# A change to a kernel

A Trainium2 kernel in raw Bass. Each change is traced through the code before it is run; then its result is given, and at the end why.

## The inputs

From the reference program:

~~~python
kernel_name = 'mk_adaln_ffn_d4_seqx_r4_10a50d'
~~~

The reference program's inputs, by name, type and shape:

~~~text
x: float32 [8, 256, 512]
cond_2048: float32 [8, 512]
L0_cond_Wq: float32 [16, 256, 16]
L0_cond_Wk: float32 [16, 256, 16]
L0_cond_Wv: float32 [16, 256, 16]
L0_cond_Wo: float32 [256, 256]
L0_ffn_Wg: float32 [512, 8]
L0_ffn_W1: float32 [8, 512, 704]
L0_ffn_W3: float32 [8, 512, 704]
L0_ffn_W2: float32 [8, 704, 512]
L0_ffn_sw1: float32 [512, 704]
L0_ffn_sw3: float32 [512, 704]
L0_ffn_sw2: float32 [704, 512]
L1_cond_W_ih: float32 [512, 1536]
L1_cond_W_hh: float32 [512, 1536]
L1_cond_b_ih: float32 [1536]
L1_cond_b_hh: float32 [1536]
L1_ffn_W_base: float32 [512, 512]
L1_ffn_b_base: float32 [512]
L1_ffn_router_W: float32 [8, 512]
L1_ffn_A: float32 [8, 16, 512]
L1_ffn_Bw: float32 [8, 512, 16]
L2_cond_coupling: float32 [512, 512]
L2_cond_bias: float32 [512]
L2_ffn_W_up: float32 [2048, 512]
L2_ffn_b_up: float32 [2048]
L2_ffn_W_down: float32 [256, 2048]
L2_ffn_b_down: float32 [256]
L2_ffn_W_q: float32 [1024, 256]
L2_ffn_keys: float32 [8, 64, 2, 64]
L2_ffn_down_embed: float32 [4096, 256]
L2_ffn_up_embed: float32 [4096, 512]
L3_cond_Wq: float32 [256, 256]
L3_cond_Wo: float32 [256, 256]
L3_ffn_A: float32 [8, 64, 512]
L3_ffn_B: float32 [8, 512, 64]
L3_ffn_Wr: float32 [8, 512]
L3_ffn_br: float32 [8]
~~~

## The kernel

This version passes the check below. Parts that the changes do not touch are left out, as marked.

~~~python
import concourse.bass as bass
from concourse import mybir
from contextlib import ExitStack, contextmanager
import numpy as np
F32=mybir.dt.float32; F16=mybir.dt.float16; U32=mybir.dt.uint32
ALU=mybir.AluOpType; ACT=mybir.ActivationFunctionType; AX=mybir.AxisListType
NB, NT, KC = 8, 256, 4
DT=0.01; S=1024.0; SW=64.0; US=1.0/(S*SW)
@contextmanager
def cleared(nc, sems):
    yield
    nc.clear_and_free_semaphores(sems)
    nc.all_engine_barrier()
def phase_semaphores(nc, stack):
    own=[]
    stack.enter_context(cleared(nc,own))
    def sem(name):
        own.append(nc.alloc_semaphore(name=name))
        return own[-1]
# ... lines 20 to 26 left out
def looped(e, first, end): return e.bass.Fori(first,end,engines=bass.OrderedEngineSet([e.engine]),hint_back_edge=True)
IND=bass.IndirectOffsetOnAxis
class NS: pass
def consts(nc, K):
    sb=K.sb
    K.ident=sb('ident',[128,128]); K.tri=sb('tri',[128,128]); K.ones=sb('ones',[128,128]); K.iota8=sb('iota8',[128,8])
    s=K.sem('s_consts')
    with nc.Block() as b:
        @b.gpsimd
        def _(e):
            G=nc.gpsimd
            G.memset(K.ident[:],0.0).then_inc(s,1)
            G.memset(K.tri[:],1.0).then_inc(s,1)
            G.memset(K.ones[:],1.0).then_inc(s,1)
            G.iota(K.iota8[:],pattern=[[1,8]],base=0,channel_multiplier=0,allow_small_or_imprecise_dtypes=True).then_inc(s,1)
# ... lines 42 to 48 stand in the diff
        NP=4
        x=side.rearrange('p (i n) -> p i n',n=512); wqk=sb('a_wqk',[128,2,2,64]); wv=sb('a_wv',[128,2,16]); wor=sb('a_wor',[128,16,256]); wos=sb('a_wos',[128,256]); pc=sb('a_pc',[128,4])
        cm=sb('a_cm',[128,4,512]); CB=sb('a_CB',[128,512]); warm=sb('a_warm',[128,8])
        QA=sb('a_QA',[128,2,512]); KA=sb('a_KA',[128,2,512]); QM=sb('a_QM',[128,512]); V4=sb('a_V4',[128,2,4,2,64]); NM=sb('a_NM',[128,4,128])
# ... lines 53 to 69 stand in the diff
                else: e.wait_ge(s_z,3)
                e.dma_start(RS[0:32,n%2],CS[32:64,n%2]).then_inc(s_rs[n%2],16)
                e.dma_start(RS[64:96,n%2],CS[96:128,n%2]).then_inc(s_rs[n%2],16)
        def evicted(e,n):
            if n>0:
                for hh in range(2): e.wait_ge(s_oc[hh],n)
        @b_.tensor
        def _(e):
            def proj(n):
                e.wait_ge(s_xp[n],16)
                if n>=1: e.wait_ge(s_qk,2*n); e.wait_ge(s_mx,8*n)
                evicted(e,4*(n-2))
                for t in range(2):
                    dst=(psP,psX[0])[t]
                    for d in range(2):
# ... lines 85 to 97 stand in the diff
                    o=hh*64; u=n*8+qc*2+hh
                    if u>=2: e.wait_ge(s_mx,u-1)
                    T.matmul(psX[hh][:,:],QA[o:o+34,n%2,qc*128:(qc+1)*128],KA[o:o+34,n%2,:],start=True,stop=True).then_inc(s_X,1)
            def turn_max(n):
                e.wait_ge(s_mx,n*8+8)
                if n>=1: e.wait_ge(s_qm,n)
                for qc in range(4):
                    i=T.transpose(psN[:,qc*128:(qc+1)*128],NM[:,qc,:],K.ident[:])
                i.then_inc(s_nt,1)
            def scores(n,kc):
                if kc==0: e.wait_ge(s_qm,n+1); evicted(e,4*(n-1))
                for hh in range(2):
                    o=hh*64; u=n*8+kc*2+hh
                    if u>=2: e.wait_ge(s_e,u-1)
                    T.matmul(psE[hh][:,:],KA[o:o+34,n%2,kc*128:(kc+1)*128],QM[o:o+34,:],start=True,stop=True).then_inc(s_L,1)
# ... lines 113 to 120 left out
            def outputs(n):
                e.wait_ge(s_ct,n+1); e.wait_ge(s_e,8*min(n+2,NP)); e.wait_ge(s_mx,8*min(n+3,NP))
                for step in range(4):
                    bank=(psE,psX)[step%2]
                    for hh in range(2):
                        o=hh*64
                        if step>=2: e.wait_ge(s_oc[hh],4*n+step-1)
                        if step<2:
                            for i in range(2):
                                sc=step*2+i
                                j=T.matmul(bank[hh][:,i*256:(i+1)*256],CT[o:o+16,n%2,sc*128:(sc+1)*128],wos[o:o+16,:],start=True,stop=True)
                        else: j=T.matmul(bank[hh][:,:],wos[o:o+16,(step-2)*128:(step-1)*128],CT[o:o+16,n%2,:],start=True,stop=True)
# ... lines 133 to 142 stand in the diff
                if more: scan(n+1,0)
                scores(n,1)
                if more: scan(n+1,1)
                context(n,0)
                scores(n,2)
                if more: scan(n+1,2)
                context(n,1)
# ... lines 150 to 156 stand in the diff
        def copy_out(e,op,n,hh,step):
            e.wait_ge(s_o[hh],4*n+step+1)
            b=2*n+hh; src=((psE,psX)[step%2])[hh]
            if step<2: op(C0T[:,2*step:2*step+2,b*256:(b+1)*256],src[:,:].rearrange('p (h t) -> p h t',h=2)).then_inc(s_oc[hh],1)
            else: op(C0N[:,b*2+step-2,:],src[:,:]).then_inc(s_oc[hh],1)
        @b_.scalar
        def _(e):
            A.activation(warm[:],K.iota8[:],ACT.Exp)
            def evac_v(n):
                e.wait_ge(s_vt,n+1)
                if n>=2: e.wait_ge(s_c,(n-2)*4+4)
                else: e.wait_ge(s_z,3)
                A.activation(V4[:,n%2,:,:,0:16],psV[:,0:128].rearrange('p (k h v) -> p k h v',k=4,h=2),ACT.Copy).then_inc(s_v4,1)
            def exps(n,kc):
                for hh in range(2):
                    e.wait_ge(s_L,n*8+kc*2+hh+1)
                    if n>=1: e.wait_ge(s_c,(n-1)*4+kc+1)
                    A.activation(PT[:,kc,hh,:],psE[hh][:,:],ACT.Exp).then_inc(s_e,1)
            def evac_c(n):
                e.wait_ge(s_c,n*4+4)
                if n>=2: e.wait_ge(s_ct,n-1); e.wait_ge(s_rs[n%2],n//2*32)
                A.activation(CS[:,n%2,:],psC[:,:],ACT.Copy).then_inc(s_cs,1)
            act=lambda o,i: A.activation(o,i,ACT.Copy)
            evac_v(0)
            for n in range(NP):
                more=n+1<NP
                if n>=1: evac_c(n-1)
                exps(n,0)
                if more: evac_v(n+1)
                for kc in range(1,4): exps(n,kc)
                if n>=1:
                    for step in range(4): copy_out(e,act,n-1,0,step)
            evac_c(NP-1)
            for step in range(4): copy_out(e,act,NP-1,0,step)
        @b_.gpsimd
# ... lines 192 to 197 stand in the diff
                    for hh in range(2): e.wait_ge(s_o[hh],4*(n-1))
                G.tensor_tensor(CT[:,n%2,:],CS[:,n%2,:],RV[:],ALU.mult).then_inc(s_ct,1)
        @b_.vector
        def _(e):
            V.memset(NM[:],0.0).then_inc(s_z,1)
            e.wait_ge(s_w,48); e.wait_ge(s_z,3); e.wait_ge(s_cm,32)
            def rows_q(n):
                e.wait_ge(s_p,2*n+1)
                V.tensor_scalar(QA[:,n%2,:],psP[:,:],pc[:,3:4],pc[:,2:3],ALU.add,ALU.mult).then_inc(s_qk,1)
            def rows_k(n):
                if n>=1: e.wait_ge(s_qk,n*2)
                V.tensor_scalar(CB[:],cm[:,n,:],pc[:,0:1],pc[:,1:2],ALU.mult,ALU.add).then_inc(s_m,1)
                e.wait_ge(s_m,n+1); e.wait_ge(s_p,2*n+2)
                if n>=2: e.wait_ge(s_L,(n-2)*8+8)
                V.scalar_tensor_tensor(KA[:,n%2,:],psX[0][:,:],pc[:,3:4],CB[:],ALU.add,ALU.mult).then_inc(s_qk,1)
            def maximum(n,qc):
                for hh in range(2):
                    e.wait_ge(s_X,n*8+qc*2+hh+1)
                    if n>=1 and qc==0: e.wait_ge(s_nt,n)
                    V.tensor_reduce(NM[:,qc,hh*64+32:hh*64+33],psX[hh][:,:],AX.X,ALU.max,negate=True).then_inc(s_mx,1)
            def rows_m(n):
                e.wait_ge(s_nt,n+1); e.wait_ge(s_qk,n*2+2)
                if n>=1: e.wait_ge(s_L,n*8)
                V.tensor_tensor(QM[:],psN[:,:],QA[:,n%2,:],ALU.add).then_inc(s_qm,1)
            def recip(n):
# ... lines 223 to 226 left out
                V.tensor_tensor(RV[:],RS[:,n%2,:],cm[:,n,:],ALU.mult).then_inc(s_rv,1)
            cp=lambda o,i: V.tensor_copy(o,i)
            rows_q(0); rows_k(0)
            for qc in range(4): maximum(0,qc)
            for n in range(NP):
# ... lines 232 to 246 stand in the diff
            for step in range(4): copy_out(e,cp,NP-1,1,step)
H=704
def bc(ap,shape): return ap.to_broadcast(shape)
def route(nc, ch, e, K, L, r, s_d, s_exp):
    V=nc.vector; n=L.shape[1]
    up=lambda a: bc(a[:].unsqueeze(2),[128,n,8])
    io=bc(K.iota8[:].unsqueeze(1),[128,n,8])
    ch.step(V.tensor_reduce(r.mx[:],L,AX.X,ALU.max))
    ch.step(V.tensor_tensor(r.d[:],L,up(r.mx),ALU.subtract))
    r.n_d=ch.n
    V.tensor_scalar(r.m[:],r.d[:],0.0,-8.0,ALU.is_ge,ALU.mult).then_inc(s_d,1)
    e.wait_ge(s_d,1)
    ch.step(V.tensor_tensor(r.m[:],r.m[:],io,ALU.add))
    ch.step(V.tensor_reduce(r.idx[:],r.m[:],AX.X,ALU.min))
    ch.step(V.tensor_scalar(r.idx[:],r.idx[:],8.0,None,ALU.add))
    ch.step(V.tensor_tensor(r.oh[:],io,up(r.idx),ALU.is_equal))
    e.wait_ge(s_exp,1)
    ch.step(V.tensor_reduce(r.gate[:],r.ex[:],AX.X,ALU.add))
    ch.step(V.reciprocal(r.gate[:],r.gate[:]))
def route_bufs(sb,t,n):
    r=NS(); r.mx=sb(t+'_mx',[128,n]); r.d=sb(t+'_d',[128,n,8]); r.m=sb(t+'_m',[128,n,8]); r.idx=sb(t+'_idx',[128,n]); r.oh=sb(t+'_oh',[128,n,8]); r.ex=sb(t+'_ex',[128,n,8]); r.gate=sb(t+'_gate',[128,n])
    return r
def moe0(nc, K, XT, s_res, C0T, C0N, side, wm, s_gw, wih_d, wg_d, w13_d, w2a_d, w2b_d, sw13_d, sw2a_d, sw2b_d, xd, oe):
    CAP=256
    with ExitStack() as c:
        sb=lambda n,s,d=F32: c.enter_context(nc.sbuf_tensor(n,s,d)); sem=K.sem
        wg=sb('m_wg',[128,4,8]); w13=[wm[:,0:8*H].rearrange('p (d n) -> p d n',d=4),side[:,0:8*H].rearrange('p (d n) -> p d n',d=4)]; w2=[sb(f'm_w2{i}',[128,6,512]) for i in range(2)]
        lg=sb('m_lg',[8,2048]); r=route_bufs(sb,'m',16)
        pos=sb('m_pos',[128,16,8]); ps1=sb('m_place',[128,16]); keep=sb('m_keep',[128,16]); gk=sb('m_gk',[128,16]); fl=sb('m_fl',[128,16]); sc=sb('m_sc',[128,16],U32); ga=sb('m_ga',[128,16],U32)
        zero=wm[:,8*H:8*H+512]; xr=sb('m_xr',[128,2,512]); XdT=side[:,5632:6656].rearrange('p (d n) -> p d n',d=4); sA=side[:,6656:7680].rearrange('p (s n) -> p s n',s=2); hT=sb('m_hT',[128,6,512]); ob=[side[:,7680:8192],sb('m_ob1',[128,512])[:]]
        ps=[c.enter_context(nc.psum_tensor(f'm_ps{i}',[128,512],F32)) for i in range(8)]
        s_w=sem('m_w'); s_wt=[sem(f'm_wt{i}') for i in range(2)]; s_l=sem('m_l'); s_lc=sem('m_lc'); s_lt=sem('m_lt'); s_ch=sem('m_ch'); s_d=sem('m_d'); s_exp=sem('m_exp')
# ... lines 279 to 281 left out
        V=nc.vector; A=nc.scalar; T=nc.tensor
# ... lines 283 to 286 left out
        def _(e):
# ... lines 288 to 309 left out
        def _(e):
            e.wait_ge(s_zf,16)
            e.wait_ge(s_idx,2)
            for i in range(16):
                e.indirect_dma_start(xd,IND(sc[:,i:i+1],0),C0N[:,i,:],None,bounds_check=2047,oob_is_err=False).then_inc(s_sc,16)
            e.wait_ge(s_sc,256)
            with looped(e,0,8) as ex:
                e.wait_ge(s_xt, ex)
                e.dma_start(xr[:],xd.rearrange('(r s p) n -> r p s n',p=128,s=2)[ex]).then_inc(s_xr,16)
            e.wait_ge(s_oe,256)
            for i in range(16):
                e.indirect_dma_start(C0N[:,i,:],None,oe,IND(ga[:,i:i+1],0),bounds_check=2047,oob_is_err=False).then_inc(s_g[i],16)
        @b_.tensor
        def _(e):
# ... lines 324 to 343 left out
            def shared(k):
                up(lambda d:C0T[:,d,bass.ds(k*512,512)],1,k*6,512)
                e.wait_ge(s_h, k*6+6)
                for dc in range(4):
                    dst=ps[4+dc%2]
# ... lines 349 to 393 left out
        def _(e):
# ... lines 395 to 429 left out
        def _(e):
# ... lines 431 to 462 left out
            for g in range(16):
                e.wait_ge(s_gt,g+1)
                dst=XT[:,:,g*128:(g+1)*128]
                V.tensor_tensor(dst,dst,ps[g%4][:,:].rearrange('p (d n) -> p d n',d=4),ALU.add).then_inc(s_gc,1)
def gates(nc, K, XT, GRZ, HQ, wih, s_gw, whi, wlo, chi, clo, bhn, whh_d, bih_d, bhh_d, wT_d):
    with ExitStack() as c:
        sb=lambda n,s,d=F32: c.enter_context(nc.sbuf_tensor(n,s,d)); sem=phase_semaphores(nc,c)
        V=nc.vector; A=nc.scalar; T=nc.tensor
        wc=sb('g_wc',[128,4,512]); bgi=sb('g_bgi',[128,12]); bhh=sb('g_bhh',[128,12])
        ps=[c.enter_context(nc.psum_tensor(f'w_ps{i}',[128,512],F32)) for i in range(8)]
        s_w=sem('w_in'); s_wc=sem('w_chunk'); s_gi=sem('w_gi'); s_gc=sem('w_gc'); s_sp=sem('w_split'); s_b=sem('w_bias')
# ... lines 474 to 476 left out
        def _(e):
            e.dma_start(bgi[:],bih_d).then_inc(s_w,16)
            e.dma_start(bhh[:],bhh_d).then_inc(s_w,16)
            for i in range(4):
                if i>0: e.wait_ge(s_sp,i*3)
                e.dma_start(wc[:],whh_d[:,:,i*512:(i+1)*512] if i<3 else wT_d).then_inc(s_wc,16)
        @b_.tensor
        def _(e):
            e.wait_ge(s_gw,16)
            with looped(e,0,4) as k:
                for m in range(12):
                    bank=m%4
                    if m<4: e.wait_ge(s_gc, k*12)
                    else: e.wait_ge(s_gc, k*12+m-3)
                    for d in range(4):
                        i=T.matmul(ps[bank][:,:],wih[:,d,m*128:(m+1)*128],XT[:,d,bass.ds(k*512,512)],start=d==0,stop=d==3)
                    i.then_inc(s_gi,1)
        @b_.scalar
        def _(e):
            e.wait_ge(s_b,2)
            with looped(e,0,4) as k:
                for m in range(12):
                    dst=GRZ[:,m,bass.ds(k*2,2),:] if m<8 else HQ[:,m-8,bass.ds(k*2,2),:]
                    e.wait_ge(s_gi, k*12+m+1)
                    A.activation(dst.rearrange('p b t -> p (b t)'),ps[m%4][:,:],ACT.Identity,bias=bgi[:,m:m+1]).then_inc(s_gc,1)
        @b_.vector
        def _(e):
            e.wait_ge(s_w,32)
            V.tensor_tensor(bgi[:,0:8],bgi[:,0:8],bhh[:,0:8],ALU.add).then_inc(s_b,1)
            V.tensor_copy(m4(bhn[:]),bc(bhh[:,8:12].unsqueeze(2),[128,4,8])).then_inc(s_b,1)
            for i in range(4):
                hi=whi[:,:,i*512:(i+1)*512] if i<3 else chi[:]
                lo=wlo[:,:,i*512:(i+1)*512] if i<3 else clo[:]
                e.wait_ge(s_wc,i*16+16)
                V.tensor_scalar(hi,wc[:],SW,None,ALU.mult).then_inc(s_sp,1)
                e.wait_ge(s_sp,i*3+1)
                V.scalar_tensor_tensor(wc[:],wc[:],SW,hi,ALU.mult,ALU.subtract).then_inc(s_sp,1)
                e.wait_ge(s_sp,i*3+2)
                V.tensor_scalar(lo,wc[:],S,None,ALU.mult).then_inc(s_sp,1)
# ... lines 516 to 518 left out
def scan(nc, K, XT, GRZ, HQ, wm, whi, wlo, chi, clo, bhn, cond_d, bias_d, wb_d, bb_d, ar_d, bw_d, wup, wdn, wup_d, wdn_d, s_pw):
    with ExitStack() as c:
        sb=lambda n,s,d=F32: c.enter_context(nc.sbuf_tensor(n,s,d)); sem=phase_semaphores(nc,c)
        V=nc.vector; G=nc.gpsimd; A=nc.scalar; T=nc.tensor
        c0=sb('s_c0',[128,32]); warm=sb('s_warm',[128,32])
# ... lines 524 to 546 left out
        hh=h*EPS/6
# ... lines 548 to 551 left out
        def _(e):
            e.dma_start(c0[:],cond_d).then_inc(s_c,16)
            e.dma_start(bi[:],bias_d).then_inc(s_c,16)
            for t,dr in ((ar,ar_d),(wb,wb_d),(bw,bw_d),(bb[:],bb_d)): e.dma_start(t,dr).then_inc(s_lw,16)
            e.wait_ge(g_h,NT)
            e.dma_start(wup,wup_d).then_inc(s_pw,16)
            e.dma_start(wdn,wdn_d).then_inc(s_pw,16)
        @b.tensor
        def _(e):
# ... lines 561 to 577 left out
            def experts(s):
# ... lines 579 to 589 left out
                if 2<=i<10:
                    for u in (2*(i-2),2*(i-2)+1):
                        dc,d=u//4,u%4
# ... lines 593 to 611 left out
        def _(e):
# ... lines 613 to 653 left out
        def _(e):
# ... lines 655 to 670 left out
        def _(e):
# ... lines 672 to 720 left out
            def experts(s,part):
# ... lines 722 to 728 left out
                    at['mk']=ch.did(V.scalar_tensor_tensor(mk[:],psh[:,128:136],mx[:,0:1],io[:],ALU.is_ge,ALU.mult))
# ... lines 730 to 735 left out
                elif i in (12,13):
                    dc=2*(i-12)+part
# ... lines 738 to 843 left out
def retrieve_experts(nc, K, XT, HQ, wm, mem, s_pw, rows_d, bup_d, bdn_d, wqr_d, keys_d, de_d, ue_d):
    with ExitStack() as c:
        sb=lambda n,s,d=F32: c.enter_context(nc.sbuf_tensor(n,s,d)); sem=phase_semaphores(nc,c)
        V=nc.vector; A=nc.scalar; T=nc.tensor; G=nc.gpsimd
# ... lines 848 to 864 left out
        bank=lambda n: c.enter_context(nc.psum_tensor(n,[128,512],F32))
        psu=[bank('p_up0'),bank('p_up1')]; psd=bank('p_dn'); pss=[[bank(f'p_sim{i}{j}') for j in range(2)] for i in range(2)]; psq=bank('p_pq')
        psz=[psu[0],psu[1],psd]; pst=pss[0]; psw=[psu,pss[1]]; pso=[psd,psq]
        s_w=sem('p_w'); s_kw=sem('p_keys'); s_kb=sem('p_kbd'); s_io=sem('p_iota'); s_m=sem('p_mm'); s_mc=sem('p_mc')
# ... lines 869 to 873 left out
        def _(e):
# ... lines 875 to 904 left out
        def _(e):
            G.iota(ior[:],pattern=[[1,128]],base=0,channel_multiplier=0,allow_small_or_imprecise_dtypes=True).then_inc(s_io,1)
            G.iota(iop[:],pattern=[[1,1]],base=0,channel_multiplier=1,allow_small_or_imprecise_dtypes=True).then_inc(s_io,1)
        @b_.tensor
        def _(e):
# ... lines 910 to 1007 left out
        def _(e):
            def hidden(s,m):
                n=s*8+m//2
                if m%2==0: e.wait_ge(s_u,n+1)
                if m==0 and s>=1: e.wait_ge(s_h,s)
                A.activation(U[:,m,:],psu[n%2][:,(m%2)*256:(m%2+1)*256],ACT.Silu,bias=bup[:,m:m+1]).then_inc(s_uc,1)
# ... lines 1014 to 1063 left out
        def _(e):
# ... lines 1065 to 1130 left out
            def product(n):
                i,q=n//4,n%4
                e.wait_ge(s_t,n+1)
                if q==0: ch.after(at['A1'])
                V.tensor_tensor(A1[:,q*16:(q+1)*16,:],pst[n%2][:,:].rearrange('p (j c) -> p j c',c=32),A1[:,q*16:(q+1)*16,:],ALU.mult).then_inc(s_pr,1)
# ... lines 1136 to 1153 left out
            def result(i):
                e.wait_ge(s_o,i+1)
                x=XT[:,:,i*128:(i+1)*128]
                V.tensor_tensor(x,x,pso[i%2][:,:].rearrange('p (d n) -> p d n',d=4),ALU.add).then_inc(s_x,1)
# ... lines 1158 to 1177 left out
            weights_hot(1)
            pairs_hot(7)
            for i in range(NTL):
                for q in range(3): pairs_hot(4*i+8+q)
# ... lines 1182 to 1209 stand in the diff
                    e.dma_start(RC[hh*32:hh*32+32,n%2,:],CS[hh*64+32:hh*64+33,n%2,:].rearrange('p (a b) -> p a b',a=32)).then_inc(s_rs[n%2],16)
                e.wait_ge(s_rc,n+1)
                e.dma_start(rd[n%2],RC[:,n%2,:]).then_inc(s_rd[n%2],16)
                e.wait_ge(s_rd[n%2],n//2*16+16)
# ... lines 1214 to 1230 stand in the diff
                e.wait_ge(s_xn,b+1)
                if n>=1: e.wait_ge(s_qs,n)
                for d in range(2):
                    i=T.matmul(psP[:,:],wq[:,n%4,d,:],xn[:,d,:],start=d==0,stop=d==1)
                i.then_inc(s_p,1)
            def scan(n,qc):
                if qc==0: e.wait_ge(s_qk,n*2+2)
                for hh in range(2):
                    o=hh*64; u=n*8+qc*2+hh
                    if u>=2: e.wait_ge(s_mx,u-1)
                    T.matmul(psX[hh][:,:],QA[o:o+34,n%2,qc*128:(qc+1)*128],KA[o:o+34,n%2,:],start=True,stop=True).then_inc(s_X,1)
            def turn_max(n):
                e.wait_ge(s_mx,n*8+8)
                if n>=1: e.wait_ge(s_qm,n)
                e.wait_ge(s_xn,(n+1)//4+1 if n<NP-1 else 8)
# ... lines 1246 to 1249 left out
            def turn_v(n):
# ... lines 1251 to 1256 left out
                i.then_inc(s_vt,1)
            def scores(n,kc):
                if kc==0: e.wait_ge(s_qm,n+1)
                for hh in range(2):
                    o=hh*64; u=n*8+kc*2+hh
                    if u>=2: e.wait_ge(s_e,u-1)
                    T.matmul(psE[hh][:,:],KA[o:o+34,n%2,kc*128:(kc+1)*128],QM[o:o+34,:],start=True,stop=True).then_inc(s_L,1)
            def context(n,kc):
                e.wait_ge(s_e,n*8+kc*2+2)
                if kc==0:
                    e.wait_ge(s_v4,n+1)
                    if n>=1: e.wait_ge(s_cs,n)
                for hh in range(2):
                    i=T.matmul(psC[hh*64:hh*64+64,:],V4[:,n%2,kc,hh*64:hh*64+64],PT[:,kc,hh,:],start=kc==0,stop=kc==3)
# ... lines 1271 to 1283 stand in the diff
                more=n+1<NP
                if more: proj(n+1)
                turn_max(n)
                if n>=1: context(n-1,3)
                scores(n,0)
                if more: scan(n+1,0)
                scores(n,1)
                if more: scan(n+1,1)
                context(n,0)
                scores(n,2)
                if more: scan(n+1,2); turn_v(n+1)
                context(n,1)
                scores(n,3)
                if n%4==2 and n//4+1<8: turn_x(n//4+1)
                if more: scan(n+1,3)
                context(n,2)
                if n%4==0 and n>=4: outproj(n//4-1)
            context(NP-1,3)
            outproj(7)
# ... lines 1303 to 1309 stand in the diff
                A.activation(xn[:,0,:],psN[:,:],ACT.Copy)
                A.activation(xn[:,1,:],psV[:,:],ACT.Copy).then_inc(s_xn,1)
            def evac_q(n):
                e.wait_ge(s_qk,n*2+2)
                if n>=1: e.wait_ge(s_vt,n)
                A.activation(qs[:],psP[:,:],ACT.Identity,bias=pc[:,3:4]).then_inc(s_qs,1)
            def evac_v(n):
                e.wait_ge(s_vt,n+1)
                if n>=2: e.wait_ge(s_c,(n-2)*4+4)
                A.activation(V4[:,n%2].rearrange('p a n -> p (a n)'),psV[:,:],ACT.Copy).then_inc(s_v4,1)
            def exps(n,kc):
                for hh in range(2):
                    e.wait_ge(s_L,n*8+kc*2+hh+1)
                    if n>=1: e.wait_ge(s_c,(n-1)*4+kc+1)
                    A.activation(PT[:,kc,hh,:],psE[hh][:,:],ACT.Exp).then_inc(s_e,1)
# ... lines 1325 to 1334 left out
            for n in range(NP):
                more=n+1<NP
# ... lines 1337 to 1345 left out
            evac_c(NP-1)
            evac_o(7)
        @b_.gpsimd
        def _(e):
            G.memset(RS[:],1.0).then_inc(s_z,1)
            for n in range(NP):
                e.wait_ge(s_rb[n%2],n//2*32+32)
                if n%4==0 and n>=4: e.wait_ge(s_o,n//4*2)
                G.tensor_tensor(CT[:,n%4,:],CS[:,n%2,:],RS[:,n%2,:],ALU.mult).then_inc(s_ct,1)
# ... lines 1355 to 1362 stand in the diff
                e.wait_ge(s_p,n+1); e.wait_ge(s_m,n//4*2+2)
                V.scalar_tensor_tensor(QA[:,n%2,:],psP[:,:],pc[:,3:4],RB[:],ALU.add,ALU.mult).then_inc(s_qk,1)
            def rows_k(n):
                if n>=2: e.wait_ge(s_L,(n-2)*8+8)
                V.scalar_tensor_tensor(KA[:,n%2,:],psP[:,:],pc[:,3:4],CB[:],ALU.add,ALU.mult).then_inc(s_qk,1)
            def maximum(n,qc):
                for hh in range(2):
                    e.wait_ge(s_X,n*8+qc*2+hh+1)
                    if n>=1 and qc==0: e.wait_ge(s_nt,n)
                    V.tensor_reduce(NM[:,qc,hh*64+32:hh*64+33],psX[hh][:,:],AX.X,ALU.max,negate=True).then_inc(s_mx,1)
            def rows_m(n):
                e.wait_ge(s_nt,n+1); e.wait_ge(s_qk,n*2+2)
                if n>=1: e.wait_ge(s_L,n*8)
                V.tensor_tensor(QM[:],psN[:,:],QA[:,n%2,:],ALU.add).then_inc(s_qm,1)
# ... lines 1377 to 1380 left out
            for qc in range(4): maximum(0,qc)
            for n in range(NP):
                more=n+1<NP
                if more:
# ... lines 1385 to 1387 left out
                if more:
                    rows_k(n+1)
                    for qc in range(4):
                        maximum(n+1,qc)
# ... lines 1392 to 1477 stand in the diff
    with ExitStack() as c:
        K=NS()
        K.sb=lambda n,s,d=F32: c.enter_context(nc.sbuf_tensor(n,s,d))
        K.sem=lambda n: c.enter_context(nc.semaphore(n))
        consts(nc,K)
        XT=K.sb('XT',[128,4,2048]); s_x=K.sem('s_x')
        xd=nc.dram_tensor('expert_rows',[2048,512],F32,kind='Internal').ap()
# ... lines 1485 to 1494 stand in the diff
            with ExitStack() as c2:
# ... lines 1496 to 1502 stand in the diff
                s_pw=c2.enter_context(nc.semaphore('p_weights'))
                with ExitStack() as c3:
                    sb=lambda n,s,d=F32: c3.enter_context(nc.sbuf_tensor(n,s,d))
                    whi=sb('g_whi',[128,4,1536],F16); wlo=sb('g_wlo',[128,4,1536],F16); chi=sb('k_whi',[128,4,512],F16); clo=sb('k_wlo',[128,4,512],F16); bhn=sb('g_bhn',[128,32])
                    gates(nc,K,XT,GRZ,HQ,wm[:].rearrange('p (d n) -> p d n',d=4),s_gw,whi,wlo,chi,clo,bhn,whh,bih,bhh,couplingT)
# ... lines 1508 to 1520 stand in the diff
    w={k:np.asarray(a) for k,a in w.items()}
    x=np.asarray(x); cond=np.asarray(cond_2048)
    rows=lambda a: a.reshape(-1,128,a.shape[-1]).transpose(1,0,2)
    vec=lambda a: a.reshape(-1,128).T
    wqk0=np.zeros((256,2,64),np.float32); pc0=np.zeros((128,4),np.float32)
    for i,n in enumerate('qk'): wqk0[:,i,0:16]=w[f'L0_cond_W{n}'][1]
    for o in (0,64):
        pc0[o:o+16]=[1,0,0.25,0]; pc0[o+32]=[0,1,0,1]; pc0[o+33]=[1e30,-1e30,1,1]
    wq3=np.zeros((256,4,2,64),np.float32)
    wq3[:,:,:,0:32]=w['L3_cond_Wq'].T.reshape(256,4,2,32)
    pc=np.zeros((128,4),np.float32)
    wo3=np.zeros((128,4,256),np.float32); wo3_=w['L3_cond_Wo'].T.reshape(4,2,32,256)
# ... lines 1533 to 1537 left out
    ins=dict(
        x_nat=x.reshape(8,2,128,512).transpose(2,0,1,3).reshape(128,16,512),
        xT=x.transpose(2,0,1).reshape(4,128,2048).transpose(1,0,2),
        cond=cond, cond32=cond.T.reshape(4,128,8).transpose(1,0,2).reshape(128,32),
        wqk0=rows(wqk0.reshape(256,128)).reshape(128,2,2,64), wv0=rows(w['L0_cond_Wv'][1]), pc0=pc0, wo0=w['L0_cond_Wo'].reshape(16,16,256).transpose(1,0,2),
# ... lines 1543 to 1552 left out
        wq=rows(w['L2_ffn_W_q']),
        keys=w['L2_ffn_keys'].transpose(2,0,3,1).reshape(2,4,2,64,64).transpose(2,3,0,1,4).reshape(128,8,64),
        deT=rows(w['L2_ffn_down_embed'].T), ue=rows(w['L2_ffn_up_embed']),
        wq3=wq3.reshape(2,128,4,128).transpose(1,2,0,3), wo3=wo3, pc=pc,
        ar3=rows(np.concatenate([w['L3_ffn_A'].reshape(512,512),w['L3_ffn_Wr']],0).T), br3=w['L3_ffn_br'].reshape(8,1),
        bw3=rows(w['L3_ffn_B'].transpose(0,2,1).reshape(512,512)))
# ... lines 1559 to 1569 left out
~~~

## The check

Each version is built for the chip and then run in the instruction-level simulator with its race detector on. The run must end, and the outputs must be finite and agree with the reference within bounds. A version can fail by a data race, a semaphore race, a deadlock, NaN or inf, wrong values, a read of memory that it has not written, or a refusal by the build. The simulator fills memory that was never written with NaN and refuses most reads of bytes that still belong to an earlier tile.

## Change 1, to the kernel above

~~~diff
--- before.py
+++ after.py
@@ -42,7 +42,7 @@
             e.wait_ge(s,4)
             G.affine_select(out=K.ident[:],in_=K.ident[:],compare_op=ALU.not_equal,fill=1.0,base=0,pattern=[[-1,128]],channel_multiplier=1)
             G.affine_select(out=K.tri[:],in_=K.tri[:],compare_op=ALU.is_ge,fill=0.0,base=0,pattern=[[1,128]],channel_multiplier=-1)
-def attn0(nc, K, C0T, C0N, side, x_nat, wqk_d, wv_d, wo_d, cond_row, pc_d):
+def attn0(nc, K, XT, s_res, C0T, C0N, side, xT_d, x_nat, wqk_d, wv_d, wo_d, cond_row, pc_d):
     with ExitStack() as c:
         sb=lambda n,s,d=F32: c.enter_context(nc.sbuf_tensor(n,s,d)); sem=phase_semaphores(nc,c)
         V=nc.vector; A=nc.scalar; T=nc.tensor; G=nc.gpsimd
@@ -53,17 +53,18 @@
         PT=sb('a_PT',[128,4,2,512]); CS=sb('a_CS',[128,2,512]); RS=sb('a_RS',[128,2,512]); RV=sb('a_RV',[128,512]); CT=sb('a_CT',[128,2,512])
         ps=[c.enter_context(nc.psum_tensor(f'a_ps{i}',[128,512],F32)) for i in range(8)]
         psE=ps[0:2]; psX=ps[2:4]; psP,psC,psN,psV=ps[4:8]
-        s_w=sem('a_w'); s_cm=sem('a_cm'); s_xp=[sem(f'a_x{i}') for i in range(NP)]; s_p=sem('a_p'); s_qk=sem('a_qk'); s_vt=sem('a_vt'); s_v4=sem('a_v4'); s_z=sem('a_z'); s_wos=sem('a_wos'); s_m=sem('a_m')
+        s_w=sem('a_w'); s_cm=sem('a_cm'); s_xp=[sem(f'a_x{i}') for i in range(NP)]; s_p=sem('a_p'); s_qk=sem('a_qk'); s_vt=sem('a_vt'); s_v4=sem('a_v4'); s_z=sem('a_z'); s_wos=sem('a_wos'); s_wr=sem('a_wsum'); s_m=sem('a_m')
         s_X=sem('a_X'); s_mx=sem('a_mx'); s_nt=sem('a_nt'); s_qm=sem('a_qm'); s_L=sem('a_L'); s_e=sem('a_e'); s_c=sem('a_c'); s_cs=sem('a_cs'); s_rs=[sem(f'a_rs{i}') for i in range(2)]; s_rc=sem('a_rc'); s_rv=sem('a_rv'); s_ct=sem('a_ct')
         s_o=[sem(f'a_o{i}') for i in range(2)]; s_oc=[sem(f'a_oc{i}') for i in range(2)]
         b_=c.enter_context(nc.Block())
         @b_.sync
         def _(e):
+            e.dma_start(x[:,0:4],x_nat[:,0:4]).then_inc(s_xp[0],16)
             for t,d in ((wqk[:],wqk_d),(wv[:],wv_d),(pc[:],pc_d)): e.dma_start(t,d).then_inc(s_w,16)
-            e.dma_start(x[:,0:4],x_nat[:,0:4]).then_inc(s_xp[0],16)
             for hh in range(2): e.dma_start(cm[hh*64:hh*64+64],cond_row.rearrange('(n h) s -> h n s',h=2)[hh].partition_broadcast(64)).then_inc(s_cm,16)
             for n in range(1,NP): e.dma_start(x[:,4*n:4*n+4],x_nat[:,4*n:4*n+4]).then_inc(s_xp[n],16)
             for o in (0,64): e.dma_start(wor[o:o+16],wo_d).then_inc(s_wos,16)
+            e.dma_start(XT[:],xT_d).then_inc(s_res,16)
             for n in range(NP):
                 e.wait_ge(s_cs,n+1)
                 if n>=2: e.wait_ge(s_rv,n-1)
@@ -85,13 +86,13 @@
                         for hh in range(2):
                             i=T.matmul(dst[hh*64:hh*64+64,:],wqk[:,d,t,:],x[:,(2*n+hh)*2+d,:],start=d==0,stop=d==1)
                     i.then_inc(s_p,1)
-                if n>=1: e.wait_ge(s_v4,n)
-                for kc in range(4):
-                    for hh in range(2):
-                        for d in range(2):
-                            u=kc*2+hh
-                            i=T.matmul(psV[:,u*16:u*16+16],x[:,(2*n+hh)*2+d,kc*128:(kc+1)*128],wv[:,d,:],start=d==0,stop=d==1)
-                i.then_inc(s_vt,1)
+            def proj_v(n,kc):
+                if kc==0 and n>=1: e.wait_ge(s_v4,n)
+                for hh in range(2):
+                    for d in range(2):
+                        u=kc*2+hh
+                        i=T.matmul(psV[:,u*16:u*16+16],x[:,(2*n+hh)*2+d,kc*128:(kc+1)*128],wv[:,d,:],start=d==0,stop=d==1)
+                if kc==3: i.then_inc(s_vt,1)
             def scan(n,qc):
                 if qc==0: e.wait_ge(s_qk,n*2+2); evicted(e,4*(n-2))
                 for hh in range(2):
@@ -133,10 +134,12 @@
                         j.then_inc(s_o[hh],1)
             e.wait_ge(s_w,48)
             proj(0)
-            for qc in range(4): scan(0,qc)
+            for qc in range(4): proj_v(0,qc); scan(0,qc)
             for n in range(NP):
                 more=n+1<NP
-                if more: proj(n+1)
+                if more:
+                    proj(n+1)
+                    for kc in range(4): proj_v(n+1,kc)
                 turn_max(n)
                 if n>=1: context(n-1,3)
                 scores(n,0)
@@ -150,7 +153,7 @@
                 scores(n,3)
                 if more: scan(n+1,3)
                 context(n,2)
-                if n==0: e.wait_ge(s_z,5)
+                if n==0: e.wait_ge(s_wr,8)
                 if n>=1: outputs(n-1)
             context(NP-1,3)
             outputs(NP-1)
@@ -192,6 +195,12 @@
         def _(e):
             G.memset(V4[:],1.0).then_inc(s_z,1)
             G.memset(RS[:],1.0).then_inc(s_z,1)
+            e.wait_ge(s_wos,32); e.wait_ge(s_z,3)
+            for k,j in enumerate((8,4,2,1)):
+                for o in (0,64):
+                    if k+o>0: e.wait_ge(s_wr,2*k+o//64)
+                    dst=wor[o:o+16,0:j,:] if j>1 else wos[o:o+16,:].unsqueeze(1)
+                    G.tensor_tensor(dst,wor[o:o+16,0:j,:],wor[o:o+16,j:2*j,:],ALU.add).then_inc(s_wr,1)
             for n in range(NP):
                 e.wait_ge(s_rv,n+1)
                 if n>=2:
@@ -232,15 +241,11 @@
                 more=n+1<NP
                 if more: rows_q(n+1); rows_k(n+1)
                 rows_m(n)
-                if n==0:
-                    e.wait_ge(s_wos,32)
                 if more:
                     for qc in range(4):
                         maximum(n+1,qc)
                         if qc==1 and n>=1: recip(n-1)
                 elif n>=1: recip(n-1)
-                if n==0:
-                    for o in (0,64): V.tensor_reduce(wos[o:o+16,:],wor[o:o+16].rearrange('p j n -> p n j'),AX.X,ALU.add).then_inc(s_z,1)
                 if n>=1:
                     for step in range(4): copy_out(e,cp,n-1,1,step)
             recip(NP-1)
@@ -1182,28 +1187,28 @@
                 weights_hot(i+2)
                 pairs_hot(4*i+11)
                 result(i)
-def attn3(nc, K, XT, CT3, wq_d, wo_d, cond_row, pc_d, rd):
+def attn3(nc, K, XT, CT3, wq_d, wo_d, cond_row, pc_d, rd, ar, br, bw, ar_d, br_d, bw_d, s_fw):
     with ExitStack() as c:
         sb=lambda n,s,d=F32: c.enter_context(nc.sbuf_tensor(n,s,d)); sem=K.sem
         V=nc.vector; A=nc.scalar; T=nc.tensor; G=nc.gpsimd
         NP=32
         wq=sb('t_wq',[128,4,2,128]); wo=sb('t_wo',[128,4,256]); pc=sb('t_pc',[128,4])
         cm=sb('t_cm',[128,8,512]); CB=sb('t_CB',[128,512]); RB=sb('t_RB',[128,512])
-        xb=sb('t_xb',[128,2,4,256]); xn=sb('t_xn',[128,2,512]); qs=sb('t_qs',[128,512])
+        xn=sb('t_xn',[128,2,512]); qs=sb('t_qs',[128,512])
         QA=sb('t_QA',[128,2,512]); KA=sb('t_KA',[128,2,512]); QM=sb('t_QM',[128,512]); V4=sb('t_V4',[128,2,4,128])
         NM=sb('t_NM',[128,4,128]); PT=sb('t_PT',[128,4,2,512]); CS=sb('t_CS',[128,2,512]); RS=sb('t_RS',[128,2,512]); RC=sb('t_RC',[64,2,16]); CT=sb('t_CT',[128,4,512]); warm=sb('t_warm',[128,8])
         ps=[c.enter_context(nc.psum_tensor(f't_ps{i}',[128,512],F32)) for i in range(8)]
         psE=ps[0:2]; psX=ps[2:4]; psP,psC,psN,psV=ps[4:8]
-        s_w=sem('t_w'); s_xb=[sem(f't_xb{i}') for i in range(2)]; s_xt=sem('t_xt'); s_xn=sem('t_xn'); s_m=sem('t_m'); s_p=sem('t_p'); s_qk=sem('t_qk'); s_qs=sem('t_qs'); s_vt=sem('t_vt'); s_v4=sem('t_v4'); s_z=sem('t_z')
+        s_w=sem('t_w'); s_c0=sem('t_cm0'); s_cw=sem('t_cm_wo'); s_xt=sem('t_xt'); s_xn=sem('t_xn'); s_m=sem('t_m'); s_p=sem('t_p'); s_qk=sem('t_qk'); s_qs=sem('t_qs'); s_vt=sem('t_vt'); s_v4=sem('t_v4'); s_z=sem('t_z')
         s_X=sem('t_X'); s_mx=sem('t_mx'); s_nt=sem('t_nt'); s_qm=sem('t_qm'); s_L=sem('t_L'); s_e=sem('t_e'); s_c=sem('t_c'); s_cs=sem('t_cs'); s_rs=[sem(f't_rs{i}') for i in range(2)]; s_rc=sem('t_rc'); s_rd=[sem(f't_rd{i}') for i in range(2)]; s_rb=[sem(f't_rb{i}') for i in range(2)]; s_ct=sem('t_ct'); s_o=sem('t_o'); s_oc=sem('t_oc')
         b_=c.enter_context(nc.Block())
         @b_.sync
         def _(e):
-            for t,dd in ((wq[:],wq_d),(wo[:],wo_d),(pc[:],pc_d),(cm[:],cond_row.partition_broadcast(128))): e.dma_start(t,dd).then_inc(s_w,16)
-            def stage(b):
-                if b>=2: e.wait_ge(s_xt,b-1)
-                e.dma_start(xb[:,b%2],XT[:,:,b*256:(b+1)*256]).then_inc(s_xb[b%2],16)
-            stage(0); stage(1)
+            for t,dd in ((wq[:],wq_d),(pc[:],pc_d)): e.dma_start(t,dd).then_inc(s_w,16)
+            e.dma_start(cm[:,0:1],cond_row[0:1].partition_broadcast(128)).then_inc(s_c0,16)
+            e.dma_start(cm[:,1:8],cond_row[1:8].partition_broadcast(128)).then_inc(s_cw,16)
+            e.dma_start(wo[:],wo_d).then_inc(s_cw,16)
+            for t,dd in ((ar,ar_d),(bw,bw_d),(br[0:8],br_d),(br[64:72],br_d)): e.dma_start(t,dd).then_inc(s_fw,16)
             def sums(n):
                 e.wait_ge(s_cs,n+1)
                 for hh in range(2):
@@ -1214,17 +1219,14 @@
                 if n>=2: e.wait_ge(s_ct,n-1)
                 for hh in range(2):
                     e.dma_start(RS[hh*64:hh*64+32,n%2,:],rd[n%2,hh*32:hh*32+32,:].rearrange('a b -> (a b)').partition_broadcast(32)).then_inc(s_rb[n%2],16)
-            for n in range(NP):
-                sums(n)
-                if n%4==0 and 2<=n//4+1<8: stage(n//4+1)
+            for n in range(NP): sums(n)
         @b_.tensor
         def _(e):
             def turn_x(b):
-                e.wait_ge(s_xb[b%2],b//2*16+16)
                 if b>=1: e.wait_ge(s_v4,b*4); e.wait_ge(s_qm,b*4-1)
                 for m in range(2):
                     for d in range(4):
-                        i=T.transpose([psN,psV][m][:,d*128:(d+1)*128],xb[:,b%2,d,m*128:(m+1)*128],K.ident[:])
+                        i=T.transpose([psN,psV][m][:,d*128:(d+1)*128],XT[:,d,b*256+m*128:b*256+(m+1)*128],K.ident[:])
                 i.then_inc(s_xt,1)
             def proj(n):
                 b=n//4
@@ -1271,13 +1273,15 @@
                 i.then_inc(s_c,1)
             def outproj(b):
                 e.wait_ge(s_ct,b*4+4)
+                if b==0: e.wait_ge(s_cw,32)
                 if b<7: e.wait_ge(s_qm,b*4+5); e.wait_ge(s_v4,b*4+6)
                 for m in range(4):
                     for h in range(4):
                         i=T.matmul([psN,psV][m//2][:,(m%2)*256:(m%2)*256+256],CT[0:96,h,m*128:(m+1)*128],wo[0:96,h,:],start=h==0,stop=h==3)
                     if m%2: i.then_inc(s_o,1)
-            e.wait_ge(s_w,64)
-            turn_x(0); proj(0)
+            turn_x(0)
+            e.wait_ge(s_w,32)
+            proj(0)
             for qc in range(4): scan(0,qc)
             turn_v(0)
             for n in range(NP):
@@ -1303,7 +1307,7 @@
         @b_.scalar
         def _(e):
             A.activation(warm[:],K.iota8[:],ACT.Exp)
-            e.wait_ge(s_w,64)
+            e.wait_ge(s_w,32)
             def evac_x(b):
                 e.wait_ge(s_xt,b+1)
                 if b>=1: e.wait_ge(s_p,b*4)
@@ -1355,8 +1359,9 @@
         @b_.vector
         def _(e):
             V.memset(NM[:],0.0).then_inc(s_z,1)
-            e.wait_ge(s_w,64); e.wait_ge(s_z,2)
+            e.wait_ge(s_w,32); e.wait_ge(s_c0,16); e.wait_ge(s_z,2)
             def masks(b):
+                if b==1: e.wait_ge(s_cw,32)
                 V.tensor_scalar(CB[:],cm[:,b,:],pc[:,0:1],pc[:,1:2],ALU.mult,ALU.add).then_inc(s_m,1)
                 V.tensor_scalar(RB[:],cm[:,b,:],pc[:,2:3],None,ALU.mult).then_inc(s_m,1)
             def rows_q(n):
@@ -1392,86 +1397,107 @@
                         if qc==1 and n>=1: recip(n-1)
                 elif n>=1: recip(n-1)
             recip(NP-1)
-def lora3(nc, K, XT, HT, ar_d, br_d, bw_d):
+def lora3(nc, K, XT, HT, ar, br, bw, s_w, out, s_x):
     with ExitStack() as c:
         sb=lambda n,s,d=F32: c.enter_context(nc.sbuf_tensor(n,s,d)); sem=K.sem
         V=nc.vector; A=nc.scalar; T=nc.tensor
-        ar=sb('f_ar',[128,4,520]); br=sb('f_br',[8,1]); bw=sb('f_bw',[128,4,512])
-        lg=sb('f_lg',[8,2048]); r=route_bufs(sb,'f',16); og=sb('f_og',[128,16,8]); ohT=sb('f_ohT',[8,2048]); ex8=sb('f_ex8',[8,512]); mk=sb('f_mk',[128,4,512]); hm=sb('f_hm',[128,4,512])
+        lg=sb('f_lg',[128,2,512]); r=route_bufs(sb,'f',16); og=sb('f_og',[128,16,8]); ohT=sb('f_ohT',[8,2048]); ex8=sb('f_ex8',[8,512]); mk=sb('f_mk',[128,4,512]); hm=sb('f_hm',[128,2,4,512])
         ps=[c.enter_context(nc.psum_tensor(f'f_ps{i}',[128,512],F32)) for i in range(8)]
-        s_w=sem('f_w'); s_l=sem('f_l'); s_lc=sem('f_lc'); s_lt=sem('f_lt'); s_ch=sem('f_ch'); s_d=sem('f_d'); s_exp=sem('f_exp'); s_oh=sem('f_oh'); s_ot=sem('f_ot'); s_otc=sem('f_otc'); s_e8=sem('f_e8')
+        psH=ps[0:4]; psT=ps[4]; psM=ps[4:6]; psL=ps[6:8]; psO=ps[6:8]
+        s_l=sem('f_l'); s_lc=sem('f_lc'); s_lt=sem('f_lt'); s_ch=sem('f_ch'); s_d=sem('f_d'); s_exp=sem('f_exp'); s_oh=sem('f_oh'); s_ot=sem('f_ot'); s_otc=sem('f_otc'); s_e8=sem('f_e8')
         s_h=sem('f_h'); s_m=sem('f_m'); s_mk=sem('f_mk'); s_hm=sem('f_hm'); s_o=sem('f_o'); s_oc=sem('f_oc')
+        cols=lambda k: slice(k*512,(k+1)*512)
         b_=c.enter_context(nc.Block())
         @b_.sync
         def _(e):
-            for t,d in ((ar,ar_d),(br,br_d),(bw,bw_d)): e.dma_start(t[:],d).then_inc(s_w,16)
+            for k in range(3):
+                e.wait_ge(s_oc,4*k+4)
+                e.dma_start(out[:,:,cols(k)],XT[:,:,cols(k)]).then_inc(s_x,16)
+            for dc in range(4):
+                e.wait_ge(s_oc,12+dc+1)
+                e.dma_start(out[:,dc,cols(3)],XT[:,dc,cols(3)]).then_inc(s_x,16)
+            e.wait_ge(s_x,16*8)
         @b_.tensor
         def _(e):
-            e.wait_ge(s_w,48)
-            for k in range(4):
-                if k>=1: e.wait_ge(s_lc,k)
+            def logits(g):
                 for d in range(4):
-                    i=T.matmul(ps[6][0:8,:],ar[:,d,512:520],HT[:,d,k*512:(k+1)*512],start=d==0,stop=d==3)
+                    for x in range(2):
+                        i=T.matmul(psL[g][x*64:x*64+8,:],ar[:,d,512:520],HT[:,d,cols(2*g+x)],start=d==0,stop=d==3)
                 i.then_inc(s_l,1)
+            def hidden(k,m):
+                if k>=1: e.wait_ge(s_hm,4*k-4+m+1)
+                for d in range(4):
+                    i=T.matmul(psH[m][:,:],ar[:,d,m*128:(m+1)*128],HT[:,d,cols(k)],start=d==0,stop=d==3)
+                i.then_inc(s_h,1)
+            def mask(k,m):
+                if 4*k+m>=2: e.wait_ge(s_mk,4*k+m-1)
+                T.matmul(psM[m%2][:,:],ex8[:,m*128:(m+1)*128],ohT[:,cols(k)],start=True,stop=True).then_inc(s_m,1)
+            def outputs(k,dc):
+                if dc==0: e.wait_ge(s_hm,4*k+4)
+                if 4*k+dc>=2: e.wait_ge(s_oc,4*k+dc-1)
+                for m in range(4):
+                    i=T.matmul(psO[dc%2][:,:],bw[:,m,dc*128:(dc+1)*128],hm[:,k%2,m,:],start=m==0,stop=m==3)
+                i.then_inc(s_o,1)
+            e.wait_ge(s_w,64)
+            logits(0); logits(1)
+            hidden(0,0)
             e.wait_ge(s_lc,4)
             for i in range(16):
-                j=T.matmul(ps[7][:,i*8:i*8+8],lg[:,i*128:(i+1)*128],K.ident[0:8,0:8],start=True,stop=True)
+                k=i//4; o=k%2*64
+                j=T.matmul(psT[:,i*8:i*8+8],lg[o:o+8,k//2,(i%4)*128:(i%4+1)*128],K.ident[o:o+8,o:o+8],start=True,stop=True)
             j.then_inc(s_lt,1)
+            for m in range(1,4): hidden(0,m)
             e.wait_ge(s_oh,1)
             for k in range(4):
                 for i in range(4):
-                    j=T.matmul(ps[k][0:8,i*128:(i+1)*128],og[:,k*4+i,:],K.ident[:],start=True,stop=True)
+                    j=T.matmul(ps[4+k][0:8,i*128:(i+1)*128],og[:,k*4+i,:],K.ident[:],start=True,stop=True)
                 j.then_inc(s_ot,1)
             e.wait_ge(s_otc,4); e.wait_ge(s_e8,1)
-            with looped(e,0,4) as k:
-                cols=bass.ds(k*512,512)
-                for m in range(4):
-                    if m<2: e.wait_ge(s_hm,k*4)
-                    else: e.wait_ge(s_hm,k*4+m-1)
-                    e.wait_ge(s_mk,k*4+m)
-                    for d in range(4):
-                        i=T.matmul(ps[5+m%2][:,:],ar[:,d,m*128:(m+1)*128],HT[:,d,cols],start=d==0,stop=d==3)
-                    i.then_inc(s_h,1)
-                    T.matmul(ps[4][:,:],ex8[:,m*128:(m+1)*128],ohT[:,cols],start=True,stop=True).then_inc(s_m,1)
-                e.wait_ge(s_hm,k*4+4)
-                e.wait_ge(s_oc,k*4)
-                for dc in range(4):
-                    for m in range(4):
-                        i=T.matmul(ps[dc][:,:],bw[:,m,dc*128:(dc+1)*128],hm[:,m,:],start=m==0,stop=m==3)
-                    i.then_inc(s_o,1)
+            for m in range(4): mask(0,m)
+            for m in range(4): hidden(1,m)
+            for k in range(4):
+                if k<3:
+                    for m in range(4): mask(k+1,m)
+                for dc in range(4): outputs(k,dc)
+                if k<2:
+                    for m in range(4): hidden(k+2,m)
         @b_.scalar
         def _(e):
-            e.wait_ge(s_w,48)
-            for k in range(4):
-                e.wait_ge(s_l,k+1)
-                A.activation(lg[:,k*512:(k+1)*512],ps[6][0:8,:],ACT.Identity,bias=br[:,0:1]).then_inc(s_lc,1)
+            e.wait_ge(s_w,64)
+            for g in range(2):
+                e.wait_ge(s_l,g+1)
+                for o in (0,64): A.activation(lg[o:o+8,g,:],psL[g][o:o+8,:],ACT.Identity,bias=br[o:o+8,0:1]).then_inc(s_lc,1)
             e.wait_ge(s_ch,2)
             A.activation(r.ex[:],r.d[:],ACT.Exp).then_inc(s_exp,1)
             for k in range(4):
                 e.wait_ge(s_ot,k+1)
-                A.activation(ohT[:,k*512:(k+1)*512],ps[k][0:8,:],ACT.Copy,scale=1.0/64).then_inc(s_otc,1)
-            with looped(e,0,4) as k:
+                A.activation(ohT[:,cols(k)],ps[4+k][0:8,:],ACT.Copy,scale=1.0/64).then_inc(s_otc,1)
+            for k in range(4):
                 for m in range(4):
                     e.wait_ge(s_m,k*4+m+1)
-                    e.wait_ge(s_hm,k*4)
-                    A.activation(mk[:,m,:],ps[4][:,:],ACT.Copy).then_inc(s_mk,1)
+                    if k>=1: e.wait_ge(s_hm,4*k-4+m+1)
+                    A.activation(mk[:,m,:],psM[m%2][:,:],ACT.Copy).then_inc(s_mk,1)
         @b_.vector
         def _(e):
             V.tensor_copy(ex8[:].rearrange('p (x r) -> p x r',r=64),bc(K.ident[0:8,0:8].unsqueeze(2),[8,8,64])).then_inc(s_e8,1)
             ch=Chain(e,s_ch,0)
             e.wait_ge(s_lt,1)
-            route(nc,ch,e,K,ps[7][:,0:128].rearrange('p (i x) -> p i x',x=8),r,s_d,s_exp)
+            route(nc,ch,e,K,psT[:,0:128].rearrange('p (i x) -> p i x',x=8),r,s_d,s_exp)
             V.tensor_tensor(og[:],r.oh[:],bc(r.gate[:].unsqueeze(2),[128,16,8]),ALU.mult).then_inc(s_oh,1)
-            with looped(e,0,4) as k:
-                cols=bass.ds(k*512,512)
+            def product(k):
                 for m in range(4):
+                    e.wait_ge(s_mk,k*4+m+1)
                     e.wait_ge(s_h,k*4+m+1)
-                    e.wait_ge(s_mk,k*4+m+1)
-                    e.wait_ge(s_o,k*4)
-                    V.tensor_tensor(hm[:,m,:],ps[5+m%2][:,:],mk[:,m,:],ALU.mult).then_inc(s_hm,1)
+                    if k>=2: e.wait_ge(s_o,4*k-4)
+                    V.tensor_tensor(hm[:,k%2,m,:],psH[m][:,:],mk[:,m,:],ALU.mult).then_inc(s_hm,1)
+            def result(k):
                 for dc in range(4):
                     e.wait_ge(s_o,k*4+dc+1)
-                    V.tensor_tensor(XT[:,dc,cols],ps[dc][:,:],XT[:,dc,cols],ALU.add).then_inc(s_oc,1)
+                    V.tensor_tensor(XT[:,dc,cols(k)],psO[dc%2][:,:],XT[:,dc,cols(k)],ALU.add).then_inc(s_oc,1)
+            product(0)
+            for k in range(4):
+                if k<3: product(k+1)
+                result(k)
 def decoder_layers(nc, x_nat, xT, cond, cond32, wqk0, wv0, pc0, wo0, wg, w13, w2a, w2b, sw13, sw2a, sw2b,
                    wih, whh, bih, bhh, wb, bb, ar1, bw1, couplingT, bias32, wup, bup, wdn, bdn, wq, keys, deT, ue,
                    wq3, wo3, pc, ar3, br3, bw3, out):
@@ -1485,10 +1511,6 @@
         rows=nc.dram_tensor('expert_places',[16,8192],F16,kind='Internal').ap()
         rd=nc.dram_tensor('sum_rows',[2,64,16],F32,kind='Internal').ap()
         oe=nc.dram_tensor('expert_out',[2048,512],F32,kind='Internal').ap()
-        with nc.Block() as b:
-            @b.sync
-            def _(e):
-                e.dma_start(XT[:],xT).then_inc(s_x,16)
         with ExitStack() as c1:
             HQ=c1.enter_context(nc.sbuf_tensor('HQ',[128,4,8,256],F32))
             v4=lambda a: a[:].rearrange('p d (b t) -> p d b t',b=NB)
@@ -1496,7 +1518,7 @@
                 GRZ=c2.enter_context(nc.sbuf_tensor('GRZ',[128,8,8,256],F32))
                 flat=GRZ[:].rearrange('p m b t -> p (m b t)')
                 C0T=HQ[:].rearrange('p d b t -> p d (b t)'); C0N=flat[:,0:8192].rearrange('p (i n) -> p i n',n=512); side=flat[:,8192:16384]
-                attn0(nc,K,C0T,C0N,side,x_nat,wqk0,wv0,wo0,cond,pc0)
+                attn0(nc,K,XT,s_x,C0T,C0N,side,xT,x_nat,wqk0,wv0,wo0,cond,pc0)
                 wm=c2.enter_context(nc.sbuf_tensor('wm',[128,6144],F32)); s_gw=K.sem('s_gw')
                 moe0(nc,K,XT,s_x,C0T,C0N,side,wm[:],s_gw,wih,wg,w13,w2a,w2b,sw13,sw2a,sw2b,xd,oe)
                 wup_s=flat[:,0:8192].rearrange('p (d n) -> p d n',d=4); wdn_s=flat[:,8192:12288].rearrange('p (c n) -> p c n',c=16)
@@ -1508,13 +1530,9 @@
                     scan(nc,K,v4(XT),GRZ,HQ,wm[:],whi,wlo,chi,clo,bhn,cond32,bias32,wb,bb,ar1,bw1,wup_s,wdn_s,wup,wdn,s_pw)
                 QT=HQ[:].rearrange('p d b t -> p d (b t)')
                 retrieve_experts(nc,K,XT,QT,wm[:],flat,s_pw,rows,bup,bdn,wq,keys,deT,ue)
-            attn3(nc,K,XT,QT,wq3,wo3,cond,pc,rd)
-            lora3(nc,K,XT,QT,ar3,br3,bw3)
-            with nc.Block() as b:
-                @b.sync
-                def _(e):
-                    e.dma_start(out,XT[:]).then_inc(s_x,16)
-                    e.wait_ge(s_x,32)
+            ar=c1.enter_context(nc.sbuf_tensor('f_ar',[128,4,520],F32)); br=c1.enter_context(nc.sbuf_tensor('f_br',[128,1],F32)); bw=c1.enter_context(nc.sbuf_tensor('f_bw',[128,4,512],F32)); s_fw=K.sem('f_w')
+            attn3(nc,K,XT,QT,wq3,wo3,cond,pc,rd,ar[:],br[:],bw[:],ar3,br3,bw3,s_fw)
+            lora3(nc,K,XT,QT,ar,br,bw,s_fw,out,s_x)
 def kernel(x, cond_2048, **w):
     import concourse.bacc as bacc
     from concourse.bass_utils import run_bass_kernel_spmd
~~~

### Trace

1. Hunks in order.
- attn0 signature gains XT, s_res, xT_d; new semaphore s_wr.
- attn0 sync: the x[:,0:4] load moves first; `XT[:]` load added on s_res (which is s_x).
- attn0 tensor: V projection split into proj_v(n,kc) (psV, s_v4, s_vt), interleaved with scan(0,qc); the `s_z,5` wait becomes `s_wr,8`.
- attn0 gpsimd: tree sum of wor into wos on s_wr; the VectorE tensor_reduce and its s_wos wait are removed.
- attn3: xb, s_xb and stage removed; loads split over s_w, s_c0, s_cw; ar, bw, br loaded on s_fw; turn_x reads XT directly.
- lora3: lg [128,2,512], hm [128,2,4,512], banks psH=0:4, psT=4, psM=4:6, psL=psO=6:8; loops unrolled; output stores moved in, on s_x.
- decoder_layers: the XT load block and the final store block removed; ar, br, bw allocated in c1.

2. attn0 s_z. Increments left: V4 memset, RS memset, NM memset = 3. The two from tensor_reduce are gone with the only printed wait for 5. All printed waits are `s_z,3`, the full count.

3. Tree sum. Waits `s_wr,2*k+o//64`: (k0,o0) none, (k0,o64) 1, (k1,o0) 2, up to (k3,o64) 7. Each instruction waits for its predecessor; the total is 8. Rows: 0:8 += 8:16, 0:4 += 4:8, 0:2 += 2:4, then wos = row 0 + row 1, the sum of 16 rows as before. Operands are SBUF, starting at partition 0 or 64, legal for GpSimd. `s_wos,32` covers both loads of the partitions read. The PE reads wos in outputs(0), after `s_wr,8`. Besides its own earlier adds, GpSimd waits only on DMAs and memsets here, so no cycle forms.

4. proj_v. For n=0 the order is proj_v(0,0), scan(0,0), and so on. x[:,0:4] was waited in proj(0), wv by `s_w,48`. Accumulation groups in psV close (d=0,1) before the next start; a later start clears bits, not data. s_vt fires on the last matmul at kc=3; the Trainium skill (TensorE: Matmul & The Clock Gate) states matmuls complete in program order. evac_v(0) waits s_vt 1, which needs scan(0,2), which needs s_mx from VectorE maximum(0,·); those need only s_X. No ScalarE dependency enters, so the later s_vt is harmless. For n+1, proj then proj_v reproduces the old order with the `s_v4,n` wait at kc=0.

5. XT load in attn0. It adds 16 to s_x, the same semaphore moe0 already receives as s_res. s_x comes from K.sem, not phase_semaphores, so attn0's clear leaves it. moe0's wait on it is left out. After attn0, s_x holds 16.

6. attn3 loads. s_w: wq, pc = 32; all three waits are 32. s_c0 16 guards cm[:,0] before masks(0). s_cw totals 32; masks(1) and outproj(0) both wait 32, the full count, and later masks follow on the same queue. turn_x(0) reads XT and ident before `s_w,32`; both come from earlier blocks, as the old stage(0) DMA also read XT unwaited. The removed waits were s_xt (guarding xb reuse) and s_xb; both go with xb. No printed attn3 line writes XT. cond_row[0:1] broadcast gives [128,1,512], matching cm[:,0:1]. s_fw: ar, bw, br twice = 64; lora3 waits 64. br is written at 0:8 and 64:72, exactly the rows read.

7. attn3 drops xb (8 KiB) and gains ar, bw, br (8320+8192+4 bytes); GRZ and wm are released by then. lora3 shrinks lg by 4 KiB and grows hm by 8 KiB.

8. lora3 logits. logits(g) writes bank 6+g at partitions 0:8 and 64:72, two groups in different quadrants, which are independent. ScalarE waits `s_l,g+1` and writes lg[o:o+8,g]; s_lc reaches 4. Chunk k=2g+x sits at lg[x*64.., g]; the turn uses o=k%2*64 and k//2, consistent. The psT matmuls (K=8) start at partitions 0 (i 0-3, 8-11) and 64 (i 4-7, 12-15), all into bank 4 in disjoint columns, with no wait between. The Trainium skill (PSUM — Partial Sum Buffer) warns that writes from different row tiles into one bank and quadrant collide when concurrent. This is a possible conflict; whether the build or the detector treats these as separate row tiles is not shown.

9. Banks 4 to 7 for the og turn. Bank 4 is rewritten after `s_oh,1`, which follows route's reads of psT. Banks 6, 7 follow `s_lc,4`. Masks into psM wait `s_otc,4`. mask u waits `s_mk,u-1`, the copy of u-2 from the same bank; u=15 waits 14. outputs u waits `s_oc,u-1`; first use of banks 6, 7 follows s_otc 4.

10. psH, mk, hm. hidden(k,m) waits s_hm 4k-4+m+1, the product that read psH[m] at k-1. The mk copy waits the same value. product(2) waits s_o 4, product(3) s_o 8, freeing hm[:,k%2]. outputs(k,0) waits s_hm 4k+4.

11. Cycle among engines? PE order: mask(0), hidden(1), mask(1), outputs(0), hidden(2), mask(2), outputs(1), hidden(3), mask(3), outputs(2), outputs(3). VectorE: product 0, 1, result 0, product 2, result 1, product 3, result 2, 3. outputs(0,2) needs result(0,0), behind product(1), whose s_h 8 and s_mk 8 come from work already issued. outputs(1,2) needs s_oc 5, behind product(2): hidden(2), mask(2), s_o 4 all earlier. outputs(2) behaves likewise with product(3). Every compute wait can be met; s_oc ends at 16.

12. Stores. Three chunk DMAs wait s_oc 4, 8, 12; four more wait 13, 14, 15, 16. Each covers the XT columns read. That is 7 DMAs, 112 in increments. The final wait is `s_x,16*8` = 128. Is this one short? Seven alone would be, but s_x keeps the 16 from the XT load of step 5. The passing code confirms it: one load plus one store waited `s_x,32`, across all blocks. 16+112 = 128, met only when all seven stores have landed. The s_x inside retrieve_experts is a local phase semaphore (`x=XT...then_inc(s_x,1)`, with s_x not among its arguments).

13. Weighing. Counts on s_z, s_wr, s_w, s_cw, s_fw and s_x all equal full totals, and no cycle appears. The riskiest closed access is the reuse of banks 4 to 7, held by `s_oh,1`, `s_lc,4` and `s_otc,4`. The open item is step 8: psT writes from partition starts 0 and 64 into one bank, issued in order on one engine to disjoint columns, a possible rather than certain fault. No certain fault was found, so a pass is forecast, with a PSUM conflict on psT the likeliest failure.

Verdict before the run: it passes the check (chance of passing: 62 in 100).

### Result

The version failed with a data race.

~~~text
PsumBankConflict: PSUM bank conflict (core 0): PE WRITE(f_ps4) and the earlier PE WRITE(f_ps4) both use PSUM bank 4, partitions 0-31, and nothing orders them: the earlier instruction is PE instruction #70600 and engine PE is only synchronized with PE instructions through #70592. PSUM collision: two Tensor Engine matmuls from different row tiles (stationary operands at SBUF partitions 0 and 64, tiling mode 32x128) write the same PSUM bank quadrant (partitions 0-127 and 0-127) without ordering. The PE array runs different row tiles of one tiling mode concurrently; on trn2 this is NRT error 1004 (PSUM_COLLISION) at 4 or more fp32 columns per matmul and silently wrong sums at 1-2 columns.
Prior Instruction I-119444 :  PE Matmult out=[dt.float32@f_ps4_set+24:[[512, 128], [1, 8]]] in=[dt.float32@ident_set:[[128, 8], [1, 8]], dt.float32@f_lg_set+384:[[1024, 8], [1, 128]]] start_tensor_calc=True stop_tensor_calc=True tile_size=(32, 128) tile_position=(0, 0) 
Current Instruction I-119445 :  PE Matmult out=[dt.float32@f_ps4_set+32:[[512, 128], [1, 8]]] in=[dt.float32@ident_set+8256:[[128, 8], [1, 8]], dt.float32@f_lg_set+65536:[[1024, 8], [1, 128]]] start_tensor_calc=True stop_tensor_calc=True tile_size=(32, 128) tile_position=(64, 0) 
~~~

## Trying a fix

Step 8 found this: I-119444 (partition 0) and I-119445 (partition 64) are the psT turns i=3 and i=4, both writing f_ps4. A repair must order the two row tiles; because `route` reads one bank, group by tile and put a completion wait on `s_lt` between groups.

~~~diff
--- before.py
+++ after.py
@@ -1443,8 +1443,12 @@
             hidden(0,0)
             e.wait_ge(s_lc,4)
-            for i in range(16):
-                k=i//4; o=k%2*64
-                j=T.matmul(psT[:,i*8:i*8+8],lg[o:o+8,k//2,(i%4)*128:(i%4+1)*128],K.ident[o:o+8,o:o+8],start=True,stop=True)
-            j.then_inc(s_lt,1)
+            for x in range(2):
+                o=x*64
+                if x==1: e.wait_ge(s_lt,1)
+                for g in range(2):
+                    for i in range(4):
+                        u=(2*g+x)*4+i
+                        j=T.matmul(psT[:,u*8:u*8+8],lg[o:o+8,g,i*128:(i+1)*128],K.ident[o:o+8,o:o+8],start=True,stop=True)
+                j.then_inc(s_lt,1)
             for m in range(1,4): hidden(0,m)
             e.wait_ge(s_oh,1)
@@ -1482,5 +1486,5 @@
             V.tensor_copy(ex8[:].rearrange('p (x r) -> p x r',r=64),bc(K.ident[0:8,0:8].unsqueeze(2),[8,8,64])).then_inc(s_e8,1)
             ch=Chain(e,s_ch,0)
-            e.wait_ge(s_lt,1)
+            e.wait_ge(s_lt,2)
             route(nc,ch,e,K,psT[:,0:128].rearrange('p (i x) -> p i x',x=8),r,s_d,s_exp)
             V.tensor_tensor(og[:],r.oh[:],bc(r.gate[:].unsqueeze(2),[128,16,8]),ALU.mult).then_inc(s_oh,1)
~~~

The eight turns from partition 0 complete before the first from partition 64 starts, so only one row tile at a time writes bank 4. The wait needs only matmuls already issued, hence no deadlock. VectorE waits for both increments, and every chunk keeps its columns. Later masks use row tile 0 and follow `s_oh` and `s_otc`. The remaining risk is a fault after the turns that the stop had hidden, though the counts recounted there agree. Chance of passing: 88 in 100.

The patched version passed the check.

The detector reported no race in the patched version; that version was not run on a chip. The patch cures the fault: one completion wait separates the two groups, and the change's `lg` layout stays. It gives up the overlap of the groups. "A repair must order the two row tiles" is too strong: separate banks would also do, with `route` reading both. Neither hunk was tested alone.

## Why change 1 failed

The deciding rule stands in the message and in the page that step 8 cites: different row tiles of one tiling mode run concurrently and may not write one bank and quadrant unordered. A chip would be harmed: both sources give error 1004 at 4 or more fp32 columns, and each matmul here writes 8.

Before the change, `lg` was `[8,2048]` at partition 0, so all these matmuls used one row tile.

The trace in hindsight. Step 8 found the lines and the rule, then left them open: "whether the build or the detector treats these as separate row tiles is not shown." The pages settle it. The Trainium skill (TensorE: Matmul & The Clock Gate) states that the row of the tile position comes from the operands' start partition in SBUF, and that small-K matmuls in distinct row groups run concurrently. With K=8 and `o` at 0 and 64, the turns on the two starts are different row tiles.

Step 13 discounted the conflict as "issued in order on one engine to disjoint columns, a possible rather than certain fault." Issue order does not prevent overlap across row tiles, and collisions go by bank and quadrant, not by column. The loop held no wait to order them, so the forecast should have been a failure by data race. The counts of steps 3, 6 and 12 (`s_wr` 8, `s_fw` 64, `s_x` 16+112=128) recount correctly, and the patched version passed with them unchanged.

To carry over. When a change makes small-K matmuls take operands from different start partitions (such as 0 and 64), check whether they write the same PSUM bank and quadrant with no wait between them. Program order on TensorE and disjoint columns do not prevent that collision.
